# A change to a kernel

A Trainium2 kernel in Tile for eight cores. Each change is traced through the code before it is run; then its result is given, and at the end why.

## The inputs

From the reference program:

~~~python
kernel_name = 'mk_hybrid_d1_jaxref_r8_64d692'
~~~

The reference program's inputs, by name, type and shape, before any split over the cores:

~~~text
L0_attn_a_x: bfloat16 [16, 256, 128]
L0_attn_a_wq: bfloat16 [128, 128]
L0_attn_a_bq: bfloat16 [128]
L0_attn_a_wk: bfloat16 [128, 128]
L0_attn_a_bk: bfloat16 [128]
L0_attn_a_wv: bfloat16 [128, 128]
L0_attn_a_bv: bfloat16 [128]
L0_attn_a_wo: bfloat16 [128, 128]
L0_attn_a_bo: bfloat16 [128]
L0_attn_b_W_qkv: bfloat16 [128, 384]
L0_attn_b_b_qkv: bfloat16 [384]
L0_attn_b_W_proj: bfloat16 [128, 128]
L0_attn_b_b_proj: bfloat16 [128]
L0_ffn_Wr: bfloat16 [128, 8]
L0_ffn_Wg: bfloat16 [8, 128, 512]
L0_ffn_Wu: bfloat16 [8, 128, 512]
L0_ffn_Wd: bfloat16 [8, 512, 128]
~~~

## The kernel

This version passes the check below.

~~~python
import math
import numpy as np
import ml_dtypes
from contextlib import ExitStack
from concourse import mybir
import concourse.bass as bass
import concourse.tile as tile
F32 = mybir.dt.float32
BF = mybir.dt.bfloat16
ALU = mybir.AluOpType
ACTF = mybir.ActivationFunctionType
AX = mybir.AxisListType
ALL = ("core_a", "core_b", "hbm")
DEPTH_SCALE = 1.0 / math.sqrt(12)
SAFE = 60.0
CAP = 128
def input_shard_spec():
    return {"L0_attn_a_x": (ALL, None, None)}
def kernel(tc, ins, outs):
    nc = tc.nc
    out = outs[0]
    x_in = ins["L0_attn_a_x"]
    V, S, T, G = nc.vector, nc.scalar, nc.tensor, nc.gpsimd
    st = ExitStack()
    with st:
        cst = st.enter_context(tc.tile_pool(name="cst", bufs=1))
        wk = st.enter_context(tc.tile_pool(name="wk", bufs=2))
        ps = st.enter_context(tc.tile_pool(name="ps", bufs=1, space=bass.MemoryType.PSUM))
        def psum(shape, dt, tag, name):
            return ps.tile(shape, dt, tag=tag, bufs={"s": 4, "po": 1, "m": 2, "y": 1}[tag], name=name)
        def after(a, b):
            tc.add_manual_dep(a.ins, b.ins.name,
                              mybir.DependencyInfo(mybir.DependencyClass.NoSync, mybir.DependencyReason.DATA),
                              reason="order")
        x_nat = cst.tile([128, 4, 128], BF, name="x_nat")
        for b in range(2):
            nc.sync.dma_start(x_nat[:, 2 * b:2 * b + 2, :], x_in[b, :, :].rearrange("(t p) c -> p t c", p=128))
        wA = cst.tile([128, 4, 128], BF, name="wA")
        kk = np.arange(128)
        tri = (kk[:, None] <= kk[None, :]).astype(np.float32)
        c_bf = np.concatenate([
            np.eye(128), tri, tri, np.ones((128, 128)), np.tile(np.arange(1, 129)[None, :], (128, 1)),
        ], axis=1).astype(ml_dtypes.bfloat16)
        c_bd = nc.inline_tensor(c_bf, name="c_bf")
        cb = cst.tile([128, 640], BF, name="cb")
        nc.scalar.dma_start(cb[:], c_bd[:, :])
        ident = cb[:, 0:128]
        triU = cb[:, 128:256]
        tri2 = cb[:, 128:384]
        ones = cb[0:1, 384:512]
        onesm = cb[:, 384:512]
        iota = cb[:, 512:640]
        for i, n in enumerate(("wq", "wk", "wv")):
            (nc.sync if i < 1 else nc.scalar).dma_start(wA[:, i, :], ins["L0_attn_a_" + n][:, :])
        bqk = cst.tile([128, 4], BF, name="bqk")
        for i, n in enumerate(("bq", "bk")):
            nc.sync.dma_start(bqk[:, i:i + 1], ins["L0_attn_a_" + n][:].rearrange("(c o) -> c o", o=1))
        c_f = np.zeros((128, 4 + 128 + 128), np.float32)
        for r in range(4):
            c_f[kk // 8 % 4 == r, r] = 1.0
        c_f[:, 4:132] = kk[:, None] // 8 == kk[None, :] // 8
        c_f[:, 132:260] = np.eye(128)
        c_fd = nc.inline_tensor(c_f, name="c_f")
        cf = cst.tile([128, 260], F32, name="cf")
        nc.scalar.dma_start(cf[:], c_fd[:, :])
        mskf = cf[:, 0:4]
        blkf = cf[:, 4:132]
        identf = cf[:, 132:260]
        brow = cst.tile([1, 4, 128], BF, name="brow")
        nc.sync.dma_start(brow[:, 0, :], ins["L0_attn_a_bv"][:].rearrange("(o c) -> o c", o=1))
        nc.scalar.dma_start(wA[:, 3, :], ins["L0_attn_a_wo"][:, :])
        nc.sync.dma_start(brow[:, 1, :], ins["L0_attn_a_bo"][:].rearrange("(o c) -> o c", o=1))
        x_prm = cst.tile([128, 2, 256], BF, name="x_prm")
        nc.sync.dma_start(x_prm[:], x_in[:, :, :].rearrange("b (p u) c -> p b (u c)", u=2))
        wr = cst.tile([128, 8], BF, name="wr")
        nc.sync.dma_start(wr[:], ins["L0_ffn_Wr"][:, :])
        wg = cst.tile([128, 8, 512], BF, name="wg")
        wu = cst.tile([128, 8, 512], BF, name="wu")
        wd = cst.tile([128, 8, 4, 128], BF, name="wd")
        for e in range(8):
            nc.sync.dma_start(wg[:, e, :], ins["L0_ffn_Wg"][e, :, :])
            nc.sync.dma_start(wu[:, e, :], ins["L0_ffn_Wu"][e, :, :])
            nc.sync.dma_start(wd[:, e, :, :], ins["L0_ffn_Wd"][e, :, :].rearrange("(p j) c -> p j c", j=4))
        wB = cst.tile([128, 384], BF, name="wB")
        nc.sync.dma_start(wB[:], ins["L0_attn_b_W_qkv"][:, :])
        wp = cst.tile([128, 128], BF, name="wp")
        nc.sync.dma_start(wp[:], ins["L0_attn_b_W_proj"][:, :])
        bqkvb = ins["L0_attn_b_b_qkv"]
        nc.sync.dma_start(bqk[:, 2:4], bqkvb[0:256].rearrange("(i c) -> c i", c=128))
        nc.sync.dma_start(brow[:, 2, :], bqkvb[256:384].rearrange("(o c) -> o c", o=1))
        nc.sync.dma_start(brow[:, 3, :], ins["L0_attn_b_b_proj"][:].rearrange("(o c) -> o c", o=1))
        onesf = cst.tile([1, 128], F32, name="onesf")
        V.memset(onesf[:], 1.0)
        mhalf = cst.tile([128, 4], F32, name="mhalf")
        V.memset(mhalf[:], -0.5)
        vaug = cst.tile([128, 4, 16, 9], BF, name="vaug")
        big8 = cst.tile([128, 4, 8], F32, name="big8")
        V.memset(big8[:], 3.0e38)
        okf = cst.tile([128, 8], F32, name="okf")
        res = cst.tile([128, 2, 256], F32, name="res")
        bqs = cst.tile([128, 1], F32, name="bqs")
        V.tensor_scalar(bqs[:], bqk[:, 0:1], 1.0 / math.sqrt(8.0), None, ALU.mult)
        PTs = [cst.tile([128, 16, 512], BF, name="PT%d" % b) for b in range(2)]
        def layernorm(src):
            st6 = wk.tile([128, 2, 6], F32, tag="st6", name="st6")
            mv = wk.tile([128, 2, 2], F32, tag="mv", name="mv")
            for i in range(2):
                V.bn_stats(st6[:, i, :], src[:, i, :])
            for i in range(2):
                V.bn_aggr(mv[:, i, :], st6[:, i, :])
            ve = wk.tile([128, 2], F32, tag="ve", name="ve")
            V.tensor_scalar_add(ve[:], mv[:, :, 1], 1e-5)
            rs = wk.tile([128, 2], F32, tag="rs", name="rs")
            G.tensor_tensor(rs[:], ve[:], mhalf[:, 0:2], ALU.pow)
            xn = wk.tile([128, 2, 128], BF, tag="xn", name="xn")
            for i in range(2):
                V.tensor_scalar(xn[:, i, :], src[:, i, :], mv[:, i, 0:1], rs[:, i:i + 1], ALU.subtract, ALU.mult)
            pt = psum([128, 2, 128], BF, "m", "pt")
            for i in range(2):
                T.transpose(pt[:, i, :], xn[:, i, :], ident)
            xT = wk.tile([128, 256], BF, tag="xT", name="xT")
            V.tensor_copy(xT[:], pt[:].rearrange("p n c -> p (n c)"))
            return xn, xT
        C = [dict(), dict()]
        def prep(b, kind):
            c = C[b]
            if kind == "a":
                xn, xT = layernorm(x_nat[:, 2 * b:2 * b + 2, :])
                Wq, Wk, Wv, Wout = (wA[:, i, :] for i in range(4))
                bq, bk = bqk[:, 0:1], bqk[:, 1:2]
                bv, bo = brow[:, 0, :], brow[:, 1, :]
            else:
                xn, xT = layernorm(res[:, b, :].rearrange("p (u c) -> p u c", u=2))
                Wq, Wk, Wv, Wout = wB[:, 0:128], wB[:, 128:256], wB[:, 256:384], wp[:]
                bq, bk = bqk[:, 2:3], bqk[:, 3:4]
                bv, bo = brow[:, 2, :], brow[:, 3, :]
            c["Wout"], c["bo"], c["xT"], c["Wv"], c["bv"] = Wout, bo, xT, Wv, bv
            yield
            pq = psum([128, 2, 256], F32, "m", "pq")
            T.matmul(pq[:, 1, :], Wk, xT[:], start=True, stop=True)
            T.matmul(pq[:, 0, :], Wq, xT[:], start=True, stop=True)
            qk = wk.tile([128, 2, 256], BF, tag="qk", name="qk")
            k4 = wk.tile([128, 4, 256], BF, tag="k4", name="k4")
            c["qk"], c["k4"] = qk, k4
            V.tensor_scalar(qk[:, 1, :], pq[:, 1, :], bk, None, ALU.add)
            qT = qk[:, 0, :]
            if kind == "a":
                S.activation(qT, pq[:, 0, :], ACTF.Identity, bias=bqs[:], scale=1.0 / math.sqrt(8.0))
            else:
                q32 = wk.tile([128, 256], F32, tag="q32", name="q32")
                V.tensor_scalar(q32[:], pq[:, 0, :], bq, None, ALU.add)
                sq = wk.tile([128, 256], F32, tag="sq", name="sq")
                fr = wk.tile([128, 3], F32, tag="fr", name="fr")
                V.tensor_tensor_reduce(sq[:], q32[:], q32[:], 1.0, 0.0, ALU.mult, ALU.add, fr[:, 0:1])
                V.tensor_reduce(fr[:, 2:3], xT[:], AX.X, ALU.add, apply_absolute_value=True)
                V.tensor_tensor_reduce(sq[:], qk[:, 1, :], qk[:, 1, :], 1.0, 0.0, ALU.mult, ALU.add, fr[:, 1:2])
                pf = psum([128, 512], F32, "m", "pf")
                T.matmul(pf[:, 0:2], blkf, fr[:, 0:2], start=True, stop=True)
                T.matmul(pf[0:1, 128:256], fr[:, 2:3], identf, start=True, stop=True)
                im = wk.tile([1, 2], F32, tag="im", name="im")
                V.reduce_max(im[:, 0:1], pf[0:1, 128:256], axis=AX.X)
                V.tensor_scalar(im[:, 1:2], im[:, 0:1], im[:, 0:1], 0.25, ALU.mult, ALU.mult)
                T.matmul(pf[:, 256:257], onesf[:], im[:, 1:2], start=True, stop=True)
                fs = wk.tile([128, 5], F32, tag="fs", name="fs")
                V.tensor_copy(fs[:, 0:2], pf[:, 0:2])
                V.tensor_scalar(fs[:, 2:3], pf[:, 256:257], fs[:, 0:1], None, ALU.mult)
                G.tensor_tensor(fs[:, 3:4], fs[:, 2:3], mhalf[:, 0:1], ALU.pow)
                V.tensor_scalar(qT, q32[:], fs[:, 3:4], None, ALU.mult)
                V.tensor_scalar(okf[:, 4 + b:5 + b], pf[:, 256:257], SAFE * SAFE, fs[:, 1:2], ALU.mult, ALU.is_ge)
            yield
            for r in range(4):
                V.tensor_scalar(k4[:, r, :], qk[:, 1, :], mskf[:, r:r + 1], None, ALU.mult)
            yield
        def vproj(b, kind):
            c = C[b]
            xT, Wv, bv = c["xT"], c["Wv"], c["bv"]
            pv = psum([128, 2, 128], F32, "m", "pv")
            for i in range(2):
                T.matmul(pv[:, i, :], xT[:, i * 128:(i + 1) * 128], Wv, start=True, stop=False)
                T.matmul(pv[:, i, :], ones, bv, start=False, stop=True)
            for i in range(2):
                V.tensor_copy(vaug[:, 2 * b + i, :, 0:8], pv[:, i, :].rearrange("p (h d) -> p h d", d=8))
            yield
        def scores(b, kind):
            c = C[b]
            k4, qT, PT = c["k4"], c["qk"][:, 0, :], PTs[b]
            c["exps"] = []
            for r in range(4):
                for g in range(4):
                    h = 4 * g + r
                    rows = slice(32 * g, 32 * g + 32)
                    p2 = psum([128, 512], F32, "s", "p2")
                    o = 128 if kind == "a" else 0
                    T.matmul(p2[:, o:256], k4[rows, r, 128:256], qT[rows, o:256], start=True, stop=True)
                    T.matmul(p2[:, 256:512], k4[rows, r, 0:128], qT[rows, :], start=True, stop=True)
                    c["exps"].append(S.activation(PT[:, h, o:512], p2[:, o:512], ACTF.Exp))
                if kind == "a":
                    d = PT[:].rearrange("p (g r) c -> p g r c", r=4)[:, :, r, 128:384]
                    V.tensor_tensor(d, d, tri2.unsqueeze(1).to_broadcast([128, 4, 256]), ALU.mult)
                yield
        def pv(b, kind):
            c, PT = C[b], PTs[b]
            po = psum([128, 2, 16, 9], F32, "po", "po")
            c["po"] = po
            for r in range(4):
                for g in range(4):
                    h = 4 * g + r
                    for u in range(2):
                        for kt in range(2):
                            blk = PT[:, h, 256 * (1 - kt):256 * (2 - kt)]
                            if kind == "a":
                                lh = blk.rearrange("p (c w) -> p c w", w=2)[:, :, u]
                            else:
                                lh = blk[:, u * 128:(u + 1) * 128]
                            T.matmul(po[:, u, h, :], lh, vaug[:, 2 * b + kt, h, :], start=(kt == 0), stop=(kt == 1))
                yield
        def fin(b, kind):
            c = C[b]
            po = c["po"]
            rd = wk.tile([128, 2, 16], F32, tag="rd", name="rd")
            V.reciprocal(rd[:], po[:, :, :, 8])
            on = wk.tile([128, 2, 16, 8], BF, tag="on", name="on")
            V.tensor_tensor(on[:], po[:, :, :, 0:8], rd[:].unsqueeze(3).to_broadcast([128, 2, 16, 8]), ALU.mult)
            pa = psum([128, 2, 128], BF, "m", "pa")
            for u in range(2):
                T.transpose(pa[:, u, :], on[:, u].rearrange("p h d -> p (h d)"), ident)
            aT = wk.tile([128, 2, 128], BF, tag="aT", name="aT")
            V.tensor_copy(aT[:], pa[:])
            pr = psum([128, 2, 128], F32, "m", "pr")
            for u in range(2):
                T.matmul(pr[:, u, :], aT[:, u, :], c["Wout"], start=True, stop=False)
                T.matmul(pr[:, u, :], ones, c["bo"], start=False, stop=True)
            src = x_prm if kind == "a" else res
            V.tensor_tensor(res[:, b, :], src[:, b, :], pr[:].rearrange("p u c -> p (u c)"), ALU.add)
            yield
        def bound_a(b):
            qk = C[b]["qk"]
            mq = wk.tile([128, 3], F32, tag="mq", name="mq")
            V.tensor_reduce(mq[:, 0:2].unsqueeze(2), qk[:], AX.X, ALU.max, apply_absolute_value=True)
            V.tensor_tensor(mq[:, 2:3], mq[:, 0:1], mq[:, 1:2], ALU.mult)
            pm = psum([128, 1], F32, "m", "pmx")
            T.matmul(pm[:], blkf, mq[:, 2:3], start=True, stop=True)
            V.tensor_scalar(okf[:, b:b + 1], pm[:], SAFE, None, ALU.is_le)
            yield
        def route(b, fi):
            c = C[b]
            xn, xT = layernorm(res[:, b, :].rearrange("p (u c) -> p u c", u=2))
            yield
            pl = psum([128, 2, 8], F32, "m", "pl")
            for t in range(2):
                T.matmul(pl[:, t, :], xT[:, t * 128:(t + 1) * 128], wr[:], start=True, stop=True)
            lg = wk.tile([128, 2, 8], F32, tag="lg", name="lg")
            V.tensor_copy(lg[:], pl[:])
            t8 = wk.tile([128, 2, 8], F32, tag="t8", name="t8")
            for t in range(2):
                V.max(t8[:, t, :], lg[:, t, :])
            bb = big8[:, 2 * b:2 * b + 2, :]
            V.tensor_copy(bb[:, :, 0:2], t8[:, :, 0:2])
            lr = wk.tile([128, 2, 8], F32, tag="lr", name="lr")
            for t in range(2):
                V.match_replace(lr[:, t, :], bb[:, t, :], lg[:, t, :], -3.0e38)
            sel = wk.tile([128, 2, 8], BF, tag="sel", name="sel")
            V.tensor_tensor(sel[:], lr[:], lg[:], ALU.not_equal)
            yield
            pp = psum([128, 2, 8], F32, "m", "pp")
            T.matmul(pp[:, 0, :], triU, sel[:, 0, :], start=True, stop=True)
            T.matmul(pp[:, 1, :], onesm, sel[:, 0, :], start=True, stop=False)
            T.matmul(pp[:, 1, :], triU, sel[:, 1, :], start=False, stop=True)
            pm = wk.tile([128, 2, 8], F32, tag="pm", name="pm")
            V.tensor_tensor(pm[:], pp[:], sel[:], ALU.mult)
            GG = wk.tile([128, 2, 8, 128], BF, tag="GG", name="GG")
            xg = wk.tile([128, 8, 128], BF, tag="xg", name="xg")
            ST = wk.tile([128, 8, 256], BF, tag="ST", name="ST")
            gt = wk.tile([128, 8], F32, tag="gt", name="gt")
            c["rt"] = (xg, ST, gt)
            for hf in range(2):
                es = slice(4 * hf, 4 * hf + 4)
                for e in range(4 * hf, 4 * hf + 4):
                    for t in range(2):
                        V.tensor_scalar(GG[:, t, e, :], iota, pm[:, t, e:e + 1], None, ALU.is_equal)
                px = psum([128, 4, 128], F32, "m", "px")
                for t in range(2):
                    T.matmul(px[:], xn[:, t, :], GG[:, t, es, :], start=(t == 0), stop=(t == 1))
                S.copy(xg[:, es, :], px[:])
                yield
            sm = wk.tile([128, 2], F32, tag="sm", name="sm")
            V.tensor_reduce(sm[:].unsqueeze(2), t8[:, :, 0:2], AX.X, ALU.add)
            ld = wk.tile([128, 2, 8], F32, tag="ld", name="ld")
            V.scalar_tensor_tensor(ld[:], lg[:], 2.0, sm[:].unsqueeze(2).to_broadcast([128, 2, 8]), ALU.mult, ALU.subtract)
            th = wk.tile([128, 2, 8], F32, tag="th", name="th")
            S.activation(th[:], ld[:], ACTF.Tanh, scale=0.5)
            cw = wk.tile([128, 2, 8], BF, tag="cw", name="cw")
            V.scalar_tensor_tensor(cw[:], th[:], 1.0, sel[:], ALU.add, ALU.mult)
            pg = psum([128, 8], F32, "m", "pgt")
            for e in range(8):
                for t in range(2):
                    T.matmul(pg[:, e:e + 1], GG[:, t, e, :], cw[:, t, e:e + 1], start=(t == 0), stop=(t == 1))
            V.tensor_scalar(gt[:], pg[:], 0.5 * DEPTH_SCALE, None, ALU.mult)
            for hf in range(2):
                es = slice(4 * hf, 4 * hf + 4)
                pS = psum([128, 4, 2, 128], BF, "m", "pS")
                for e in range(4):
                    for t in range(2):
                        T.transpose(pS[:, e, t, :], GG[:, t, 4 * hf + e, :], ident)
                S.copy(ST[:, es, :], pS[:].rearrange("p e t c -> p e (t c)"))
                yield
            mx = wk.tile([128, 1], F32, tag="mxp", name="mxp")
            V.tensor_reduce(mx[:], pm[:], AX.XY, ALU.max)
            k = (2 if fi == 0 else 6) + b
            V.tensor_scalar(okf[:, k:k + 1], mx[:], float(CAP), None, ALU.is_le)
            yield
        def experts(b, dst):
            c = C[b]
            xg, ST, gt = c["rt"]
            py = psum([128, 2, 128], F32, "y", "py")
            c["silus"] = []
            for e in range(8):
                pg = psum([128, 4, 128], F32, "s", "pg")
                pu = psum([128, 4, 128], F32, "s", "pu")
                for j in range(4):
                    T.matmul(pg[:, j, :], wg[:, e, j::4], xg[:, e, :], start=True, stop=True)
                for j in range(4):
                    T.matmul(pu[:, j, :], wu[:, e, j::4], xg[:, e, :], start=True, stop=True)
                sg = wk.tile([128, 4, 128], BF, tag="sg", bufs=3, name="sg")
                c["silus"].append(S.activation(sg[:], pg[:], ACTF.Silu))
                hh = wk.tile([128, 4, 128], BF, tag="hh", bufs=3, name="hh")
                V.tensor_tensor(hh[:], sg[:], pu[:], ALU.mult)
                pe = psum([128, 128], F32, "po", "pe")
                for j in range(4):
                    T.matmul(pe[:], hh[:, j, :], wd[:, e, j, :], start=(j == 0), stop=(j == 3))
                yb = wk.tile([128, 128], BF, tag="yb", bufs=3, name="yb")
                S.activation(yb[:], pe[:], ACTF.Copy, scale=gt[:, e:e + 1])
                for u in range(2):
                    T.matmul(py[:, u, :], ST[:, e, u * 128:(u + 1) * 128], yb[:], start=(e == 0 and u == 0), stop=(e == 7), skip_group_check=True)
                yield
            V.tensor_tensor(dst[:, b, :], res[:, b, :], py[:].rearrange("p u c -> p (u c)"), ALU.add)
            yield
        def run(*gens):
            for g in gens:
                for _ in g:
                    pass
        def chain(*gens):
            for g in gens:
                yield from g
        def zeros(b):
            G.memset(vaug[:, 2 * b:2 * b + 2, :, 8:9], 1.0)
            G.memset(PTs[b][:, :, 0:128], 0.0)
            yield
        def step(*gens):
            for g in gens:
                next(g, None)
        mine = cst.tile([128, 2, 256], BF, name="mine")
        lastsilu = None
        for fi, kind in enumerate("ab"):
            sc0, sc1 = scores(0, kind), scores(1, kind)
            p0, p1 = pv(0, kind), pv(1, kind)
            if kind == "a":
                run(prep(0, kind))
                q1 = prep(1, kind)
                side = chain(vproj(0, kind), zeros(0), q1, vproj(1, kind), zeros(1))
            else:
                q1 = None
                side = chain(prep(1, kind), vproj(1, kind))
            step(sc0, side, side, side, sc0, side, p0, side, sc0, side, p0, side, sc0, p0)
            run(side)
            step(sc1, p0, p0)
            if lastsilu is not None:
                after(C[0]["exps"][0], lastsilu)
            after(C[1]["exps"][0], C[0]["exps"][-1])
            r0 = chain(fin(0, kind), route(0, fi))
            step(r0, r0, sc1, p1, r0, r0, sc1, p1, r0, r0, sc1, p1, r0, r0)
            lastexp = C[1]["exps"][-1]
            dst = res if fi == 0 else mine
            x0 = experts(0, dst)
            r1 = chain(p1, fin(1, kind), route(1, fi))
            step(r1, r1, x0, r1, x0, r1)
            run(r0)
            for _ in range(8):
                step(r1, x0)
            run(r1, x0)
            after(C[0]["silus"][0], lastexp)
            x1 = experts(1, dst)
            if kind == "a":
                side = chain(prep(0, "b"), vproj(0, "b"), bound_a(0), bound_a(1))
            else:
                side = iter(())
            step(x1)
            for _ in range(9):
                step(x1, side)
            run(x1, side)
            after(C[1]["silus"][0], C[0]["silus"][-1])
            lastsilu = C[1]["silus"][-1]
        every = cst.tile([128, 8, 512], BF, name="every")
        with tc.collective(replica_groups=[list(range(8))], shared_outs=[every[:]], sems=1) as cc:
            (recv,) = cc.sems
            cc.remote_dma_broadcast_einops(every[:], mine[:].rearrange("p b c -> p (b c)"), remote_sem=recv, repeat="R p f -> S p R f")
            cc.wait_inc(recv, 16, acquire=[every[:]])
        nc.sync.dma_start(out[:, :, :].rearrange("(r b) (p u) c -> p r b (u c)", b=2, u=2),
                          every[:].rearrange("p r (b f) -> p r b f", b=2))
~~~

## The check

Each version is built for the chip and then run in the instruction-level simulator with its race detector on. The run must end, and the outputs must be finite and agree with the reference within bounds. A version can fail by a data race, a semaphore race, a deadlock, NaN or inf, wrong values, a read of memory that it has not written, or a refusal by the build. The simulator fills memory that was never written with NaN and refuses most reads of bytes that still belong to an earlier tile. Tile gives a tile its slot at its first write; tiles of one tag take their slots in the order in which the code first writes them, while other ready work may be reordered; a deadlock over slots is found when the kernel is built.

## Change 1, to the kernel above

~~~diff
--- before.py
+++ after.py
@@ -47,7 +47,6 @@
         ident = cb[:, 0:128]
         triU = cb[:, 128:256]
         tri2 = cb[:, 128:384]
-        ones = cb[0:1, 384:512]
         onesm = cb[:, 384:512]
         iota = cb[:, 512:640]
         for i, n in enumerate(("wq", "wk", "wv")):
@@ -66,10 +65,12 @@
         mskf = cf[:, 0:4]
         blkf = cf[:, 4:132]
         identf = cf[:, 132:260]
-        brow = cst.tile([1, 4, 128], BF, name="brow")
-        nc.sync.dma_start(brow[:, 0, :], ins["L0_attn_a_bv"][:].rearrange("(o c) -> o c", o=1))
+        bbc = cst.tile([128, 4, 128], BF, name="bbc")
+        def bload(i, ap):
+            nc.sync.dma_start(bbc[:, i, :], ap.rearrange("(o c) -> o c", o=1).to_broadcast([128, 128]))
+        bload(0, ins["L0_attn_a_bv"][:])
         nc.scalar.dma_start(wA[:, 3, :], ins["L0_attn_a_wo"][:, :])
-        nc.sync.dma_start(brow[:, 1, :], ins["L0_attn_a_bo"][:].rearrange("(o c) -> o c", o=1))
+        bload(1, ins["L0_attn_a_bo"][:])
         x_prm = cst.tile([128, 2, 256], BF, name="x_prm")
         nc.sync.dma_start(x_prm[:], x_in[:, :, :].rearrange("b (p u) c -> p b (u c)", u=2))
         wr = cst.tile([128, 8], BF, name="wr")
@@ -87,15 +88,17 @@
         nc.sync.dma_start(wp[:], ins["L0_attn_b_W_proj"][:, :])
         bqkvb = ins["L0_attn_b_b_qkv"]
         nc.sync.dma_start(bqk[:, 2:4], bqkvb[0:256].rearrange("(i c) -> c i", c=128))
-        nc.sync.dma_start(brow[:, 2, :], bqkvb[256:384].rearrange("(o c) -> o c", o=1))
-        nc.sync.dma_start(brow[:, 3, :], ins["L0_attn_b_b_proj"][:].rearrange("(o c) -> o c", o=1))
+        bload(2, bqkvb[256:384])
+        bload(3, ins["L0_attn_b_b_proj"][:])
         onesf = cst.tile([1, 128], F32, name="onesf")
         V.memset(onesf[:], 1.0)
         mhalf = cst.tile([128, 4], F32, name="mhalf")
         V.memset(mhalf[:], -0.5)
         vaug = cst.tile([128, 4, 16, 9], BF, name="vaug")
-        big8 = cst.tile([128, 4, 8], F32, name="big8")
-        V.memset(big8[:], 3.0e38)
+        dumi = cst.tile([128, 4], F32, name="dumi")
+        V.memset(dumi[:], 0.0)
+        resb = cst.tile([128, 2, 256], F32, name="resb")
+        okt = cst.tile([128, 8], F32, name="okt")
         okf = cst.tile([128, 8], F32, name="okf")
         res = cst.tile([128, 2, 256], F32, name="res")
         bqs = cst.tile([128, 1], F32, name="bqs")
@@ -122,19 +125,25 @@
             V.tensor_copy(xT[:], pt[:].rearrange("p n c -> p (n c)"))
             return xn, xT
         C = [dict(), dict()]
+        def addb(b, kind):
+            src = x_prm if kind == "a" else res
+            i = 1 if kind == "a" else 3
+            V.tensor_tensor(resb[:, b, :].rearrange("p (u c) -> p u c", u=2), src[:, b, :].rearrange("p (u c) -> p u c", u=2),
+                            bbc[:, i, :].unsqueeze(1).to_broadcast([128, 2, 128]), ALU.add)
+            yield
         def prep(b, kind):
             c = C[b]
             if kind == "a":
                 xn, xT = layernorm(x_nat[:, 2 * b:2 * b + 2, :])
                 Wq, Wk, Wv, Wout = (wA[:, i, :] for i in range(4))
                 bq, bk = bqk[:, 0:1], bqk[:, 1:2]
-                bv, bo = brow[:, 0, :], brow[:, 1, :]
+                bv = bbc[:, 0, :]
             else:
                 xn, xT = layernorm(res[:, b, :].rearrange("p (u c) -> p u c", u=2))
                 Wq, Wk, Wv, Wout = wB[:, 0:128], wB[:, 128:256], wB[:, 256:384], wp[:]
                 bq, bk = bqk[:, 2:3], bqk[:, 3:4]
-                bv, bo = brow[:, 2, :], brow[:, 3, :]
-            c["Wout"], c["bo"], c["xT"], c["Wv"], c["bv"] = Wout, bo, xT, Wv, bv
+                bv = bbc[:, 2, :]
+            c["Wout"], c["xT"], c["Wv"], c["bv"] = Wout, xT, Wv, bv
             yield
             pq = psum([128, 2, 256], F32, "m", "pq")
             T.matmul(pq[:, 1, :], Wk, xT[:], start=True, stop=True)
@@ -176,10 +185,9 @@
             xT, Wv, bv = c["xT"], c["Wv"], c["bv"]
             pv = psum([128, 2, 128], F32, "m", "pv")
             for i in range(2):
-                T.matmul(pv[:, i, :], xT[:, i * 128:(i + 1) * 128], Wv, start=True, stop=False)
-                T.matmul(pv[:, i, :], ones, bv, start=False, stop=True)
-            for i in range(2):
-                V.tensor_copy(vaug[:, 2 * b + i, :, 0:8], pv[:, i, :].rearrange("p (h d) -> p h d", d=8))
+                T.matmul(pv[:, i, :], xT[:, i * 128:(i + 1) * 128], Wv, start=True, stop=True)
+            V.tensor_tensor(vaug[:, 2 * b:2 * b + 2, :, 0:8], pv[:].rearrange("p t (h d) -> p t h d", d=8),
+                            bv.rearrange("p (h d) -> p h d", d=8).unsqueeze(1).to_broadcast([128, 2, 16, 8]), ALU.add)
             yield
         def scores(b, kind):
             c = C[b]
@@ -195,8 +203,9 @@
                     T.matmul(p2[:, 256:512], k4[rows, r, 0:128], qT[rows, :], start=True, stop=True)
                     c["exps"].append(S.activation(PT[:, h, o:512], p2[:, o:512], ACTF.Exp))
                 if kind == "a":
+                    eng = V if b == 0 else G
                     d = PT[:].rearrange("p (g r) c -> p g r c", r=4)[:, :, r, 128:384]
-                    V.tensor_tensor(d, d, tri2.unsqueeze(1).to_broadcast([128, 4, 256]), ALU.mult)
+                    eng.tensor_tensor(d, d, tri2.unsqueeze(1).to_broadcast([128, 4, 256]), ALU.mult)
                 yield
         def pv(b, kind):
             c, PT = C[b], PTs[b]
@@ -228,10 +237,8 @@
             V.tensor_copy(aT[:], pa[:])
             pr = psum([128, 2, 128], F32, "m", "pr")
             for u in range(2):
-                T.matmul(pr[:, u, :], aT[:, u, :], c["Wout"], start=True, stop=False)
-                T.matmul(pr[:, u, :], ones, c["bo"], start=False, stop=True)
-            src = x_prm if kind == "a" else res
-            V.tensor_tensor(res[:, b, :], src[:, b, :], pr[:].rearrange("p u c -> p (u c)"), ALU.add)
+                T.matmul(pr[:, u, :], aT[:, u, :], c["Wout"], start=True, stop=True)
+            V.tensor_tensor(res[:, b, :], resb[:, b, :], pr[:].rearrange("p u c -> p (u c)"), ALU.add)
             yield
         def bound_a(b):
             qk = C[b]["qk"]
@@ -244,51 +251,65 @@
             yield
         def route(b, fi):
             c = C[b]
-            xn, xT = layernorm(res[:, b, :].rearrange("p (u c) -> p u c", u=2))
-            yield
+            src = res[:, b, :].rearrange("p (u c) -> p u c", u=2)
+            st6 = wk.tile([128, 2, 6], F32, tag="st6", name="st6")
+            mv = wk.tile([128, 2, 2], F32, tag="mv", name="mv")
+            xc = wk.tile([128, 2, 128], BF, tag="xc", name="xc")
+            pt = psum([128, 2, 128], BF, "m", "pt")
+            for i in range(2):
+                V.bn_stats(st6[:, i, :], src[:, i, :])
+                V.bn_aggr(mv[:, i, :], st6[:, i, :])
+                V.tensor_scalar(xc[:, i, :], src[:, i, :], mv[:, i, 0:1], None, ALU.subtract)
+                T.transpose(pt[:, i, :], xc[:, i, :], ident)
+            xT = wk.tile([128, 256], BF, tag="xT", name="xT")
+            V.tensor_copy(xT[:], pt[:].rearrange("p n c -> p (n c)"))
+            yield
+            ve = wk.tile([128, 2], F32, tag="ve", name="ve")
+            V.tensor_scalar_add(ve[:], mv[:, :, 1], 1e-5)
+            rs = wk.tile([128, 2], F32, tag="rs", name="rs")
+            G.tensor_tensor(rs[:], ve[:], mhalf[:, 0:2], ALU.pow)
             pl = psum([128, 2, 8], F32, "m", "pl")
             for t in range(2):
                 T.matmul(pl[:, t, :], xT[:, t * 128:(t + 1) * 128], wr[:], start=True, stop=True)
-            lg = wk.tile([128, 2, 8], F32, tag="lg", name="lg")
-            V.tensor_copy(lg[:], pl[:])
             t8 = wk.tile([128, 2, 8], F32, tag="t8", name="t8")
             for t in range(2):
-                V.max(t8[:, t, :], lg[:, t, :])
-            bb = big8[:, 2 * b:2 * b + 2, :]
-            V.tensor_copy(bb[:, :, 0:2], t8[:, :, 0:2])
-            lr = wk.tile([128, 2, 8], F32, tag="lr", name="lr")
-            for t in range(2):
-                V.match_replace(lr[:, t, :], bb[:, t, :], lg[:, t, :], -3.0e38)
+                V.max(t8[:, t, :], pl[:, t, :])
             sel = wk.tile([128, 2, 8], BF, tag="sel", name="sel")
-            V.tensor_tensor(sel[:], lr[:], lg[:], ALU.not_equal)
-            yield
+            V.tensor_tensor(sel[:], pl[:], t8[:, :, 1:2].to_broadcast([128, 2, 8]), ALU.is_ge)
             pp = psum([128, 2, 8], F32, "m", "pp")
             T.matmul(pp[:, 0, :], triU, sel[:, 0, :], start=True, stop=True)
             T.matmul(pp[:, 1, :], onesm, sel[:, 0, :], start=True, stop=False)
             T.matmul(pp[:, 1, :], triU, sel[:, 1, :], start=False, stop=True)
+            xn = wk.tile([128, 2, 128], BF, tag="xn", name="xn")
+            for i in range(2):
+                V.tensor_scalar(xn[:, i, :], xc[:, i, :], rs[:, i:i + 1], None, ALU.mult)
             pm = wk.tile([128, 2, 8], F32, tag="pm", name="pm")
             V.tensor_tensor(pm[:], pp[:], sel[:], ALU.mult)
+            sm = wk.tile([128, 2, 1], F32, tag="sm", name="sm")
+            V.tensor_tensor(sm[:], t8[:, :, 0:1], t8[:, :, 1:2], ALU.add)
+            ld = wk.tile([128, 2, 8], F32, tag="ld", name="ld")
+            V.scalar_tensor_tensor(ld[:], pl[:], 2.0, sm[:].to_broadcast([128, 2, 8]), ALU.mult, ALU.subtract)
+            yield
             GG = wk.tile([128, 2, 8, 128], BF, tag="GG", name="GG")
             xg = wk.tile([128, 8, 128], BF, tag="xg", name="xg")
             ST = wk.tile([128, 8, 256], BF, tag="ST", name="ST")
             gt = wk.tile([128, 8], F32, tag="gt", name="gt")
             c["rt"] = (xg, ST, gt)
-            for hf in range(2):
-                es = slice(4 * hf, 4 * hf + 4)
-                for e in range(4 * hf, 4 * hf + 4):
+            for es in (slice(0, 2), slice(2, 4), slice(4, 8)):
+                n = es.stop - es.start
+                for e in range(es.start, es.stop):
                     for t in range(2):
                         V.tensor_scalar(GG[:, t, e, :], iota, pm[:, t, e:e + 1], None, ALU.is_equal)
-                px = psum([128, 4, 128], F32, "m", "px")
+                px = psum([128, n, 128], F32, "m", "px")
                 for t in range(2):
                     T.matmul(px[:], xn[:, t, :], GG[:, t, es, :], start=(t == 0), stop=(t == 1))
                 S.copy(xg[:, es, :], px[:])
                 yield
-            sm = wk.tile([128, 2], F32, tag="sm", name="sm")
-            V.tensor_reduce(sm[:].unsqueeze(2), t8[:, :, 0:2], AX.X, ALU.add)
-            ld = wk.tile([128, 2, 8], F32, tag="ld", name="ld")
-            V.scalar_tensor_tensor(ld[:], lg[:], 2.0, sm[:].unsqueeze(2).to_broadcast([128, 2, 8]), ALU.mult, ALU.subtract)
             th = wk.tile([128, 2, 8], F32, tag="th", name="th")
-            S.activation(th[:], ld[:], ACTF.Tanh, scale=0.5)
+            hr = wk.tile([128, 2], F32, tag="hr", name="hr")
+            V.tensor_scalar(hr[:], rs[:], 0.5, None, ALU.mult)
+            for t in range(2):
+                S.activation(th[:, t, :], ld[:, t, :], ACTF.Tanh, scale=hr[:, t:t + 1])
             cw = wk.tile([128, 2, 8], BF, tag="cw", name="cw")
             V.scalar_tensor_tensor(cw[:], th[:], 1.0, sel[:], ALU.add, ALU.mult)
             pg = psum([128, 8], F32, "m", "pgt")
@@ -296,6 +317,7 @@
                 for t in range(2):
                     T.matmul(pg[:, e:e + 1], GG[:, t, e, :], cw[:, t, e:e + 1], start=(t == 0), stop=(t == 1))
             V.tensor_scalar(gt[:], pg[:], 0.5 * DEPTH_SCALE, None, ALU.mult)
+            yield
             for hf in range(2):
                 es = slice(4 * hf, 4 * hf + 4)
                 pS = psum([128, 4, 2, 128], BF, "m", "pS")
@@ -304,10 +326,13 @@
                         T.transpose(pS[:, e, t, :], GG[:, t, 4 * hf + e, :], ident)
                 S.copy(ST[:, es, :], pS[:].rearrange("p e t c -> p e (t c)"))
                 yield
-            mx = wk.tile([128, 1], F32, tag="mxp", name="mxp")
-            V.tensor_reduce(mx[:], pm[:], AX.XY, ALU.max)
+            mx = wk.tile([128, 4], F32, tag="mxp", name="mxp")
+            V.tensor_reduce(mx[:, 0:1], pm[:], AX.XY, ALU.max)
+            V.tensor_reduce(mx[:, 1:3].unsqueeze(2), sel[:], AX.X, ALU.add)
+            V.tensor_tensor(mx[:, 3:4], mx[:, 1:2], mx[:, 2:3], ALU.max)
             k = (2 if fi == 0 else 6) + b
-            V.tensor_scalar(okf[:, k:k + 1], mx[:], float(CAP), None, ALU.is_le)
+            V.tensor_scalar(okf[:, k:k + 1], mx[:, 0:1], float(CAP), None, ALU.is_le)
+            V.tensor_scalar(okt[:, k - 2:k - 1], mx[:, 3:4], 2.0, None, ALU.is_le)
             yield
         def experts(b, dst):
             c = C[b]
@@ -343,7 +368,7 @@
             for g in gens:
                 yield from g
         def zeros(b):
-            G.memset(vaug[:, 2 * b:2 * b + 2, :, 8:9], 1.0)
+            V.memset(vaug[:, 2 * b:2 * b + 2, :, 8:9], 1.0)
             G.memset(PTs[b][:, :, 0:128], 0.0)
             yield
         def step(*gens):
@@ -356,32 +381,32 @@
             p0, p1 = pv(0, kind), pv(1, kind)
             if kind == "a":
                 run(prep(0, kind))
-                q1 = prep(1, kind)
-                side = chain(vproj(0, kind), zeros(0), q1, vproj(1, kind), zeros(1))
+                side = chain(vproj(0, kind), zeros(0), prep(1, kind), vproj(1, kind), zeros(1), addb(0, "a"), addb(1, "a"))
             else:
-                q1 = None
-                side = chain(prep(1, kind), vproj(1, kind))
+                side = chain(prep(1, kind), vproj(1, kind), addb(1, "b"))
             step(sc0, side, side, side, sc0, side, p0, side, sc0, side, p0, side, sc0, p0)
             run(side)
-            step(sc1, p0, p0)
+            step(p0, p0)
+            r0 = chain(fin(0, kind), route(0, fi))
+            step(r0, sc1, p1, r0, r0, sc1, p1, r0, r0, sc1, p1, r0, sc1)
             if lastsilu is not None:
                 after(C[0]["exps"][0], lastsilu)
             after(C[1]["exps"][0], C[0]["exps"][-1])
-            r0 = chain(fin(0, kind), route(0, fi))
-            step(r0, r0, sc1, p1, r0, r0, sc1, p1, r0, r0, sc1, p1, r0, r0)
             lastexp = C[1]["exps"][-1]
+            dummy = S.activation(dumi[:, 1:2], dumi[:, 0:1], ACTF.Silu)
+            after(dummy, lastexp)
             dst = res if fi == 0 else mine
             x0 = experts(0, dst)
             r1 = chain(p1, fin(1, kind), route(1, fi))
-            step(r1, r1, x0, r1, x0, r1)
+            step(r1, r1, x0, r0, r1, x0, r0, r1, r0, r0)
             run(r0)
             for _ in range(8):
                 step(r1, x0)
             run(r1, x0)
-            after(C[0]["silus"][0], lastexp)
+            after(C[0]["silus"][0], dummy)
             x1 = experts(1, dst)
             if kind == "a":
-                side = chain(prep(0, "b"), vproj(0, "b"), bound_a(0), bound_a(1))
+                side = chain(prep(0, "b"), vproj(0, "b"), addb(0, "b"), bound_a(0), bound_a(1))
             else:
                 side = iter(())
             step(x1)
~~~

### Trace

1. The diff, in its order.
   - `ones` and `brow` go. `bbc` [128,4,128] BF is filled by four broadcast DMAs through `bload`.
   - `big8` goes. `dumi`, `resb`, `okt` arrive in `cst` (bufs=1).
   - `addb` writes `resb`. `prep` drops `bo`; `vproj` and `fin` lose their bias matmuls.
   - `scores(1,"a")` masks on GpSimd.
   - `route` is rewritten: `xc`, late `rs`/`xn`, PSUM reads of `pl`, threshold selection, three gather groups, `hr`, and a new `yield` after `gt`. Tags `m`, `xc`, `xn`, `rs`, `sm`, `hr` are touched.
   - `mx` widens, and `okt` columns are written.
   - `zeros` uses V for the ones column.
   - The driver's `step(...)` lists change, and a dummy Silu with order edges is added.

2. Bias loads. `ap.rearrange("(o c) -> o c", o=1).to_broadcast([128, 128])` reads one row 128 times and names each destination element once. The Trainium skill lets a DMA source repeat but not a destination. `bbc[:, 0, :]` is loaded before `vproj`, index 1 before `addb(.,"a")`, and 2 and 3 are traced in the preamble before any "b" use. Closed.

3. `vproj`. Each `pv[:, i, :]` is now a single matmul with `start=True, stop=True`. The Vector add has one PSUM input (`pv`) and one SBUF input (`bv`, partition 0), within the one-PSUM-input rule. It writes columns 0:8 of `vaug`; `zeros` writes column 8. For b=0 the side steps run `vproj(0)`, `zeros(0)` before the first `p0`. Closed.

4. `addb` and `fin`. Does `resb[:, b, :]` exist before `fin(b)`?
   - In "a", both addb calls sit at the end of `side`, and `run(side)` precedes `r0`.
   - In "b", `addb(0,"b")` is in the x1 side chain, after `run(r1, x0)` has written `res[:, 0, :]`.
   - `addb(1,"b")` is in the next pass's `side`, after x1 finished `res[:, 1, :]`.
   All writers precede their readers.

5. GpSimd mask. `d` and `tri2` are both SBUF, so GpSimd never touches PSUM. The region is columns 128:384 of the heads of trip r, written by the `Exp` activations just before, and `p1` trip r follows `sc1` trip r. Across-core ordering is not involved, because the mask works within each partition. Closed.

6. `route` operands.
   - `V.max` takes only `pl`. `sel` takes `pl` with `t8`, and `ld` takes `pl` with `sm`: one PSUM input each.
   - GpSimd computes `rs` from SBUF `ve` and `mhalf`.
   - The activation scale `hr` is [128,1] per t.
   - Uncentred scale check: `pl` holds the logits divided by `rs`, a positive factor per token, so the top two are unchanged. `ld` times `0.5*rs` restores the old Tanh argument.
   Values agree up to rounding, and no operand rule is broken.

7. Tag `m`, 2 slots. In the second segment `pl` and `pp` are both live. `pl` is last read by `ld`, which needs `sm` (SBUF) and no third `m` tile. `px` comes only after that. No cycle appears here.

8. Yields of `r0 = chain(fin(0, kind), route(0, fi))`, numbered by `next` call:
   - 1: fin.
   - 2: xc, pt, xT.
   - 3: pl through `ld`.
   - 4, 5, 6: gather groups 0:2, 2:4, 4:8.
   - 7: Tanh, `cw`, `V.tensor_scalar(gt[:], ...)`.
   - 8: `ST` half 0.
   - 9: `ST` half 1.
   - 10: `mx`, `okf`, `okt`.
   Before the change the same chain had 8: fin, layernorm, selection, two gathers, two `ST` halves (gt computed in the first of them), mx.

9. The old driver ran `step(r0, r0, sc1, p1, r0, r0, sc1, p1, r0, r0, sc1, p1, r0, r0)`, which is 8 calls of `r0`. All of `xg`, `gt` and `ST` were therefore traced before `x0`.

   The new line is `step(r0, sc1, p1, r0, r0, sc1, p1, r0, r0, sc1, p1, r0, sc1)`. `r0` stands at positions 1, 4, 5, 8, 9, 12, which is 6 calls. `sc1` has 4 and `p1` has 3, each `p1` behind its `sc1`. After this line `xg` is complete, but `gt` and `ST` have no write.

10. Next: `step(r1, r1, x0, r0, r1, x0, r0, r1, r0, r0)`. Is the first `x0` before call 7 of `r0`? The two `r1` calls run the last trip of `p1` and then `fin(1)`. Neither writes the `gt` or `ST` of b=0. Then `x0` is called for the first time with `r0` still at 6.

11. What does one `next(x0)` trace? `experts` is untouched by the hunks: its only yield inside the loop follows the whole of trip e. `xg, ST, gt = c["rt"]` succeeds, since `c["rt"]` was set in call 4. Trip e=0 then traces the gate and up matmuls, Silu, `hh`, and `pe`. After those comes `S.activation(yb[:], pe[:], ACTF.Copy, scale=gt[:, e:e + 1])`, which reads `gt[:, 0:1]`. Last, `T.matmul(py[:, u, :], ST[:, e, u * 128:(u + 1) * 128], yb[:], ...)` reads `ST[:, 0, :]`.

    Neither tile has a write in the program at that point: `gt` is written by call 7 and `ST[:, 0:4]` by call 8, both traced later.

12. Could dependency tracking save this? Tile derives dependencies from the access history. A read traced first makes the later write a write-after-read, so that write is ordered behind the read rather than before it. No manual edge runs from `gt` or `ST` writers to expert 0; the `after` calls touch only exps, silus and `dummy`. In the first pass (fi=0) the tags `gt` and `ST` have had no earlier tile, so the read meets no valid bytes.

13. Second `x0` (e=1): `r0` has had 7 calls, so `gt` is written, but `ST[:, 1, :]` is not until call 8. It reads unwritten `ST` too. After that `r0` calls 8, 9, 10 follow and e=2 onward is sound. Route for b=1 is finished by `run(r1, x0)` before `x1`, so only b=0 is hit. The same schedule repeats for fi=1.

14. Remaining places. `dummy` reads `dumi[:, 0:1]`, which was memset, and writes column 1. Its edges go lastexp → dummy → first silu, with no return path seen. `after(C[0]["exps"][0], lastsilu)` now follows more traced instructions, but names the same two. `okt` columns k-2 run 0, 1, 4, 5 within 8. `hr` is written before the Tanh.

15. Weighing. The fault of step 11 is fixed by trace order, so it holds on every schedule: expert 0 of batch 0 reads `gt`, then `ST`, before any write. A read of never-written tiles is the expected first report. If the builder refuses a read of a tile that has no slot, or its slot wait never ends, H or D would be named instead; NaN in the output would be a later sign of the same fault. The forecast is a read of unwritten memory.

Verdict before the run: it reads memory that it has not written, or goes out of bounds (chance of passing: 4 in 100).

### Result

The version read memory that it had not written, or went out of bounds.

~~~text
concourse.bass_interp.WorkerFailure: Worker process crashed during simulation: 1 (exit code 1), 2 (exit code 1), 3 (exit code 1), 4 (exit code 1), 5 (exit code 1), 6 (exit code 1), 7 (exit code 1), 8 (exit code 1)
Worker 1 raised RuntimeError: Attempt to read data for sbuf tensor gt_502 (id: 65) accessed memory that's uninitialized
(The other workers' errors are in this exception's `raised`, and on stderr.)
~~~

## Trying a fix

Step 11 found this: `gt_502`, reported uninitialized by Worker 1, is the `gt` read by trip 0 of `experts(0, dst)`; step 11 also names `ST`, and step 13 adds expert 1's read of it. Calls 7 and 8 of `r0` must precede the first `x0`; reordering its `step` line supplies both and keeps the interleaving.

~~~diff
--- before.py
+++ after.py
@@ -399,5 +399,5 @@
             x0 = experts(0, dst)
             r1 = chain(p1, fin(1, kind), route(1, fi))
-            step(r1, r1, x0, r0, r1, x0, r0, r1, r0, r0)
+            step(r1, r1, r0, r0, x0, r1, x0, r0, r1, r0)
             run(r0)
             for _ in range(8):
~~~

Call 7 writes `gt` and call 8 writes `ST` for experts 0 to 3 before the first `x0`; call 9 writes the other half before expert 4. No `m` tile stays in use across a yield, and `fin(1)` still precedes the first `pe`, so slot order looks safe. The remaining risk is a hidden fault in the rewritten routing, such as a selection changed by the rounding of `xc`, which the early stop could have concealed. Chance of passing: 88 in 100.

The patched version passed the check.

The run confirms that the reordered line cures the fault: `gt` and the first half of `ST` are traced before expert 0 reads them. It proves nothing of a chip, where the patched version was not run. "must precede the first `x0`" holds only while one call traces the whole trip; a `yield` before `pe` would let expert 0's gate and up matmuls be traced ahead of them, but it is no cure alone: in the failing line the second `x0` would then read `ST[:, 0, :]` with only seven calls of `r0` made. Given up is tracing expert 0 ahead of `r0` calls 7 and 8.

## Why change 1 failed

The deciding rule comes from the code: a generator issues its instructions in the order of the `next` calls. Tile's access tracking makes a write traced after a read wait for that read and never supplies it. The original kernel made all eight `r0` calls before `x0`, so its chain was complete; the changed one made six of ten, so expert 0's read of `gt` was traced before the write in call 7.

The result on a chip would be wrong too: the code issues the read first, so expert 0 would be scaled by stale SBUF bytes (not run).

The trace in hindsight. The forecast was right. Step 11 decided it, resting on the counts in steps 8 to 10, which recount correctly, as do the seven calls at the second `x0` in step 13. Step 6's label "Uncentred" is wrong: `xc` has the mean subtracted, and only the scaling by `rs` is left out of `pl`. The result settles step 15's doubt whether the build would refuse or hang: the program was built and the simulator refused the read. The second fault, `ST` read unwritten by experts 0 and 1, follows from the code but was never reached by the failing run. The patched version lacks it, since call 8 now precedes both reads and `run(r0)` ends the chain before expert 4 is traced.

To carry over. When a change splits or lengthens a generator or edits a `step(...)` list, count the `next` calls each producer has had at each call of the consumer, and check that every part of a tile which that call reads before its yield is already written.
